# A change to a kernel

A Trainium2 kernel in raw Bass. Each change is traced through the code before it is run; then its result is given, and at the end why.

## The inputs

From the reference program:

~~~python
kernel_name = 'mk_decoder_postln_d2_seqx_r8_5cd9e2'
~~~

The reference program's inputs, by name, type and shape:

~~~text
x: float32 [32, 64, 128]
ctx_1024: float32 [32, 64, 128]
L0_attn_ln1_g: float32 [128]
L0_attn_ln1_b: float32 [128]
L0_attn_ln2_g: float32 [128]
L0_attn_ln2_b: float32 [128]
L0_attn_W1: float32 [128, 512]
L0_attn_b1: float32 [512]
L0_attn_W2: float32 [512, 128]
L0_attn_b2: float32 [128]
L0_xattn_Wq: float32 [128, 128]
L0_xattn_bq: float32 [128]
L0_xattn_Wk: float32 [128, 128]
L0_xattn_bk: float32 [128]
L0_xattn_Wv: float32 [128, 128]
L0_xattn_bv: float32 [128]
L0_xattn_Wo: float32 [128, 128]
L0_xattn_bo: float32 [128]
L0_ffn_wg: float32 [128, 8]
L0_ffn_w1: float32 [8, 128, 512]
L0_ffn_b1: float32 [8, 512]
L0_ffn_w2: float32 [8, 512, 128]
L0_ffn_b2: float32 [8, 128]
L1_attn_W_write: float32 [128, 128]
L1_attn_W_read: float32 [128, 128]
L1_attn_decay: float32 []
L1_attn_log_alpha: float32 []
L1_xattn_w: float32 [128]
L1_xattn_u: float32 [128]
L1_ffn_attention_mask: float32 [4, 1, 512, 512]
L1_ffn_position_ids: int32 [4, 512]
L1_ffn_router_w: float32 [128, 1]
L1_ffn_router_b: float32 [1]
L1_ffn_wq: float32 [128, 128]
L1_ffn_wk: float32 [128, 128]
L1_ffn_wv: float32 [128, 128]
L1_ffn_wo: float32 [128, 128]
L1_ffn_w1: float32 [128, 512]
L1_ffn_w2: float32 [512, 128]
L1_ffn_ln1: float32 [128]
L1_ffn_ln2: float32 [128]
~~~

## The kernel

This version passes the check below. Parts that the changes do not touch are left out, as marked.

~~~python
from contextlib import ExitStack
import numpy as np
import concourse.bass as bass
from concourse import mybir
F32 = mybir.dt.float32
BF16 = mybir.dt.bfloat16
I32 = mybir.dt.int32
ALU = mybir.AluOpType
ACT = mybir.ActivationFunctionType
AX = mybir.AxisListType.X
B, S, D = 32, 64, 128
T = B * S
P = 128
NT = T // P
NQ = NT // 4
H, HD = 16, 8
# ... lines 17 to 19 left out
E, TOPK = 8, 2
CAP = TOPK * ((T + E - 1) // E)
CT = CAP // P
LN_EPS = 1e-5
# ... lines 24 to 27 left out
BPS = P // KEEP
NS = B // BPS
BT = NT // NS
VW = 2 * (HD + 1)
def constants():
    p = np.arange(P)
    pos, seq = p % S, p // S
    k = np.arange(S)
    c = {}
    c["ident"] = np.eye(P)
    c["band"] = np.where(np.abs(pos[:, None] - k[None, :]) <= 32, 0.0, NEG)
    W = 16
# ... lines 40 to 45 stand in the diff
    c["earlier_row"] = p[:, None] < p[None, :]
    c["ones"] = np.ones((P, P))
    c["fold"] = pos[:, None] == k[None]
# ... lines 49 to 58 left out
    c["first_choice"] = np.tile(E - np.arange(E)[None], (P, 1))
    c["rank_base"] = np.tile((P * np.arange(CT))[None], (P, 1))
    c["row"] = p[:, None]
    c["tile_from_1"] = np.tile(1 + np.arange(TOPK * NT)[None], (P, 1))
    c["spare"] = P + TOPK * T + P * np.arange(E * CT)[None] + p[:, None]
    c["slot_base"] = KEEP * ((2 * np.arange(NT)[None] + seq[:, None]) % BPS) + 1
    sp, sk = p % 64, k
    c["slot_block"] = np.where((sp[:, None] // KEEP == sk[None] // KEEP) & (sk[None] % KEEP < NSEL), 0.0, NEG)
    c["inv_freq"] = np.tile((1.0 / np.float32(10000.0) ** (np.arange(0, HD, 2, dtype=np.float32) / np.float32(HD)))[None], (P, 1))
    c["scan_carry"] = np.tile((np.arange(2 * NT) > 0)[None], (P, E))
    at, cols = {}, []
    n = 0
    first = ("ident", "band", "window", "npad", "pad_ceiling", "head_of_row")
    for name in [*first, *(n for n in c if n not in first)]:
        a = c[name]
        a = np.asarray(a, np.float32)
        at[name] = (n, a.shape[1])
# ... lines 76 to 79 left out
def build(nc, io):
    with ExitStack() as ctx:
        def sb(name, shape, dt=F32):
            return ctx.enter_context(nc.sbuf_tensor(name, [P] + shape, dt))
        def sem(name):
            return ctx.enter_context(nc.semaphore(name))
        x_tok = sb("x_tok", [NT, D])
        x_side = sb("x_side", [NT, D])
        work = sb("work", [NT, D])
        xT0 = sb("xT0", [T + 1])
        xT = xT0[:, 1:T + 1]
        ctxT = sb("ctxT", [T])
        q_diag = sb("q_diag", [NT, 2, P])
# ... lines 93 to 111 left out
        mask_bf = sb("mask_bf", [2, S], BF16)
        row_index_bf = sb("row_index_bf", [P], BF16)
        rows = sb("rows", [8, D])
# ... lines 115 to 121 stand in the diff
        wg = sb("wg", [E])
        mw1 = sb("mw1", [E, F])
        mw2 = sb("mw2", [E, FC, D])
# ... lines 125 to 132 left out
        w_pos = sb("w_pos", [2, NT])
        fqkv = sb("fqkv", [3 * D])
        wqkv = sb("wqkv", [3 * D])
# ... lines 136 to 143 stand in the diff
        slot_angle = sb("slot_angle", [2, NS, 4])
        slot_trig = sb("slot_trig", [2, NS, 4])
        routing = sb("routing", [2048])
        ROUTE = {"onehot": 0, "logits": 256, "eq": 384, "gate": 512, "tot": 640, "run": 896, "at": 1152, "m0": 1408,
# ... lines 148 to 155 left out
        token_rows = nc.dram_tensor("token_rows", (T, D), F32, kind="Internal").ap()
        choice_rows = nc.dram_tensor("choice_rows", (TOPK * T + E * CAP, D), F32, kind="Internal").ap()
        def expert_x(e):
            return q_diag[:, 2 * e:2 * e + 2].rearrange("p t g n -> p (t g) n")
# ... lines 160 to 170 left out
        def rope_z(g, which, half):
            at = 3072 + g * 512 + which * 256 + half * P
# ... lines 173 to 185 left out
        def con_at(name):
            a, n = CONST_AT[name]
            return con[:, a:a + n]
        ident = con_at("ident")
        COL = {"bq": 0, "bk": 2, "b1": 4, "u": 8, "w": 9, "ln1": 10, "ln2": 11, "router": 12, "decay": 13,
# ... lines 191 to 194 left out
        bank = ctx.enter_context(nc.psum_tensor("bank", [P, 8, 512], F32))
        s_con = sem("s_con")
        s_x = sem("s_x")
        s_k_in = [sem(f"keys_in{q}") for q in range(NQ)]
        s_quad_in = [sem(f"quad_in{q}") for q in range(NQ)]
        s_q_in = [sem(f"queries_in{q}") for q in range(NQ)]
        s_w = sem("s_w")
        s_out = sem("s_out")
        s_setup = sem("s_setup")
        stage_end = sem("stage_end")
        s_dve = sem("s_dve")
        s_pool = sem("s_pool")
        s_act = sem("s_act")
        s_pe = sem("s_pe")
        def names(stage, *what):
            return {n: sem(f"{stage}_{n}") for n in what}
# ... lines 211 to 224 left out
        ATT = ("spread", "scores", "shifted", "exp", "transposed", "evacuated", "weighted", "taken", "max", "pad")
        att = {s: names(s, *ATT[:n]) for s, n in (("self", len(ATT) - 2), ("cross", len(ATT)), ("slots", len(ATT) - 2))}
        LNS = ("stats", "rstd", "y", "yT", "yT_out")
# ... lines 228 to 233 stand in the diff
        ln["ln1"]["banks"] = ln["ln3"]["banks"] = (7,)
        ln["ln5"]["banks"], ln["ln6"]["banks"], ln["ln7"]["banks"] = (3,), (4,), (5,)
        s_h, s_hT, s_o = (sem(n) for n in ("ffn_h", "ffn_hT", "ffn_out"))
        s_mh, s_mhT, s_mo = (sem(n) for n in ("moe_h", "moe_hT", "moe_out"))
        s_norm1 = names("norm1", "summed", "shift")
        s_side, s_shift = sem("s_side"), sem("s_shift")
        s_kv, s_q, s_v_free, s_k_free, s_q_free = (sem(n) for n in ("s_kv", "s_q", "s_v_free", "s_k_free", "s_q_free"))
        s_oT, s_oTs, s_wo = sem("s_oT"), sem("s_oTs"), sem("s_wo")
        s_r = names("route", "logits", "chosen", "ranks", "gap", "exp", "slots", "rows", "hot", "hot2", "found")
        s_moe = names("experts", "zeroed", "stored", "turned", "xT", "out")
        s_moe_in = [sem(f"moe_in{e}") for e in range(E)]
        s_moe_st = [sem(f"moe_placed{i}") for i in (0, 1)]
        s_lin = names("lin", "w", "w_sb", "consts", "one_plus", "scores", "masked", "v", "v_sb", "read", "taken", "gated", "added")
        s_rec = names("rec", "ready", "rates", "exp", "ekv", "sum", "tok", "taken", "scan", "exp_k")
        s_sel = names("sel", "weights", "wcol", "rows", "ranked", "sel", "half", "half_sb", "gathered", "turned", "selT", "back", "share", "kept", "out")
# ... lines 249 to 259 stand in the diff
            return bank[:, 6 + i % 2, 0:H * (HD + 1)].rearrange("p (h e) -> p h e", e=HD + 1)
        def att_spread(pool, s, n, before=None, after=None, mult=nc.gpsimd.tensor_tensor, first=0):
            hm = con_at("head_of_row")[:, None, :, None].to_broadcast([P, 2, HG, S])
            for i in range(first, n):
                if before:
                    before(i)
                if i >= 2:
                    pool.wait_ge(s["scores"], i - 1)
                mult(k_heads[:, i % 2], k_comp[:, i, :, None, :].to_broadcast([P, 2, HG, S]),
# ... lines 269 to 275 stand in the diff
                                     start=True, stop=True)
            def put_mask(bk):
                nc.tensor.matmul(bank[:, bk, :], mask_lhs, mask_of(bk // 2), start=True, stop=True)
            def scores(i):
                if have_q:
                    have_q(i)
                if seed:
# ... lines 283 to 292 left out
                for g in (0, 1):
                    for rg in (0, 1):
                        r = slice(64 * rg, 64 * rg + 64)
                        last = nc.tensor.matmul(bank[:, 2 * (i % 2) + rg, g * 256:(g + 1) * 256], q_diag[r, i, g],
# ... lines 297 to 307 left out
            def weigh(i):
                if have_v:
                    have_v(i)
                pe.wait_ge(s["evacuated"], i + 1)
                if i >= 2:
                    pe.wait_ge(s["taken"], i - 1)
                for hp in range(H // 2):
                    for b in (0, 1):
                        at = hp * P + b * S
                        last = nc.tensor.matmul(bank[b * S:(b + 1) * S, 6 + i % 2, hp * VW:(hp + 1) * VW],
                                                probsT[:, i % 2, at:at + S], v_pair[:, 2 * i + b, hp],
                                                start=True, stop=True)
                last.then_inc(s["weighted"], 1)
            keep_streaming(fill[0])
# ... lines 322 to 336 stand in the diff
        def att_act(act, s, n, pad, beside=None, also=None):
            def evac(i):
                act.wait_ge(s["transposed"], i + 1)
                if i >= 2:
                    act.wait_ge(s["weighted"], i - 1)
                nc.scalar.copy(probsT[:, i % 2], bank[:, 4:6, :].rearrange("p a n -> p (a n)")).then_inc(s["evacuated"], 1)
            for i in range(n):
                if i >= 1:
                    evac(i - 1)
                if pad:
                    act.wait_ge(s["max"], i + 1)
                    if i >= 4:
                        act.wait_ge(s["taken"], i - 3)
                    nc.scalar.activation(pad_exp[:, i % 4], neg_max0[:, i % 4], ACT.Exp).then_inc(s["pad"], 1)
                act.wait_ge(s["shifted"], i + 1)
                nc.scalar.activation(probs[:, i % 2], probs[:, i % 2], ACT.Exp).then_inc(s["exp"], 1)
                if also:
                    also(i)
            if beside:
                beside()
            evac(n - 1)
        def att_dve(dve, s, n, pad, link, also=None, beside=None):
            def step(i, j):
                if i is not None:
                    m, capped = neg_max[:, i % 2], neg_cap[:, i % 2]
                    sc = bank[:, 2 * (i % 2):2 * (i % 2) + 2, :].rearrange("p a (h k) -> p (a h) k", k=S)
                    dve.wait_ge(s["scores"], i + 1)
                    have_m = link.mark(nc.vector.tensor_reduce(m, sc, AX, ALU.max, negate=True))
                if j is not None:
                    d, r = denom[:, j % 2], r_denom[:, j % 2]
                    sums = o_view(j)[:, :, HD]
                    dve.wait_ge(s["weighted"], j + 1)
                    if pad:
                        dve.wait_ge(s["pad"], j + 1)
                        have_d = link.mark(nc.vector.scalar_tensor_tensor(
                            d, pad_exp[:, j % 4], con_at("npad"), sums, ALU.mult, ALU.add))
                    else:
                        have_r = link.mark(nc.vector.reciprocal(r, sums))
                if i is not None:
                    link.wait(have_m)
                    if pad:
                        if i >= 4:
                            dve.wait_ge(s["pad"], i - 3)
                        nc.vector.tensor_scalar(neg_max0[:, i % 4], m, 0.0, None, ALU.min).then_inc(s["max"], 1)
                        have_m = link.mark(nc.vector.tensor_scalar(capped, m, con_at("pad_ceiling"), None, ALU.min))
                        m = capped
                if j is not None and pad:
                    link.wait(have_d)
                    have_r = link.mark(nc.vector.reciprocal(r, d))
                if i is not None:
                    link.wait(have_m)
                    if i >= 2:
                        dve.wait_ge(s["transposed"], i - 1)
                    nc.vector.tensor_tensor(head_view(probs[:, i % 2]), sc, m[:, :, None].to_broadcast([P, H, S]),
                                            ALU.add).then_inc(s["shifted"], 1)
                if j is not None:
                    link.wait(have_r)
                    nc.vector.tensor_tensor(work[:, j].rearrange("p (h d) -> p h d", d=HD), o_view(j)[:, :, 0:HD],
                                            r[:, :, None].to_broadcast([P, H, HD]), ALU.mult).then_inc(s["taken"], 1)
                if also:
                    also(i if i is not None else j + 3)
            for i in range(n + 3):
                if beside and i == n + 2:
                    beside()
                step(i if i < n else None, i - 3 if i >= 3 else None)
        def ln_stats(s, t):
            def f(link):
                link(nc.vector.bn_stats(stats[:, t], work[:, t]))
                nc.vector.bn_aggr(mv[:, t], stats[:, t]).then_inc(s["stats"], 1)
            return f
        def ln_apply(dve, s, t, out):
            dve.wait_ge(s["rstd"], s["quads"] + t // 4 + 1)
            return nc.vector.tensor_scalar(out, work[:, t], mv[:, t, 0:1], rstd[:, t:t + 1], ALU.subtract, ALU.mult)
        def ln_dve(dve, s, link, head, tail, lag=8):
# ... lines 411 to 422 left out
        def rstd_of(pool, s, q, link, eps=LN_EPS):
            t = 4 * q
            pool.wait_ge(s["stats"], s["tiles"] + t + 4)
            link(nc.gpsimd.tensor_scalar(var_e[:, t:t + 4], mv[:, t:t + 4, 1], eps, None, ALU.add))
            nc.gpsimd.tensor_tensor(rstd[:, t:t + 4], var_e[:, t:t + 4], neg_half[:, t:t + 4], ALU.pow).then_inc(s["rstd"], 1)
        def ln_pool(pool, s, link, eps=LN_EPS):
            for q in range(NQ):
                rstd_of(pool, s, q, link, eps)
        def ln_pe(pe, s, quad, src, other=None):
            banks = s.get("banks", (6, 7))
            bk = banks[quad % len(banks)] if other is None else other
            if s["quads"] + quad >= len(banks):
                pe.wait_ge(s["yT_out"], s["quads"] + quad + 1 - len(banks))
            for j in range(4):
                t = 4 * quad + j
                pe.wait_ge(s["y"], s["tiles"] + t + 1)
                last = nc.tensor.transpose(bank[:, bk, j * P:(j + 1) * P], src[:, t], ident)
            last.then_inc(s["yT"], 1)
        def ln_act(act, s, quad, other=None):
            act.wait_ge(s["yT"], s["quads"] + quad + 1)
            banks = s.get("banks", (6, 7))
# ... lines 444 to 450 stand in the diff
                 (fqkv[:, :], "fqkv"), (fwo[:, :], "L1_ffn_wo"), (fw1[:, :], "L1_ffn_w1"), (fw2[:, :, :], "fw2"))
        N_W = len(LOADS) + 1
# ... lines 453 to 458 left out
        def _(sp):
            sp.dma_start(con[:, 0:CON_FIRST], io["const"][:, 0:CON_FIRST]).then_inc(s_con, 16)
            for q in range(NQ):
                sp.dma_start(k_comp[:, 4 * q:4 * q + 4], io["k_self"][:, 4 * q:4 * q + 4]).then_inc(s_k_in[q], 16)
                sp.dma_start(q_diag[:, 4 * q:4 * q + 4], io["q_self"][:, 4 * q:4 * q + 4]).then_inc(s_q_in[q], 16)
                sp.dma_start(v_pair[:, 8 * q:8 * q + 8], io["v_self"][:, 8 * q:8 * q + 8]).then_inc(s_quad_in[q], 16)
                if q == 1:
                    sp.dma_start(x_tok[:, :, :], io["x"]).then_inc(s_x, 16)
# ... lines 467 to 470 left out
            sp.dma_start(choice_rows[0:TOPK * T, :].rearrange("(n p) d -> p n d", p=P),
# ... lines 472 to 474 left out
            for q in range(NQ):
                sp.wait_ge(ln["ln4"]["y"], ln["ln4"]["tiles"] + 4 * q + 4)
                sp.dma_start(token_rows[q * 512:(q + 1) * 512, :].rearrange("(n p) d -> p n d", p=P),
                             x_tok[:, 4 * q:4 * q + 4]).then_inc(s_moe["stored"], 16)
# ... lines 479 to 481 left out
            for q in range(NQ):
                for k, dst in ((0, x_side[:, 4 * q:4 * q + 4]), (1, k_comp[:, 4 * q:4 * q + 4].rearrange("p t g s -> p t (g s)"))):
                    at = k * T + q * 512
                    sp.dma_start(dst, choice_rows[at:at + 512, :].rearrange("(n p) d -> p n d", p=P)).then_inc(s_quad_in[q], 16)
            for q in range(NQ):
# ... lines 487 to 490 left out
                sp.dma_start(io["out"][:, 4 * q:4 * q + 4], x_tok[:, 4 * q:4 * q + 4]).then_inc(s_out, 16)
# ... lines 492 to 494 left out
        def _(pool):
            link = Chain(pool, s_pool)
            tt, ts = nc.gpsimd.tensor_tensor, nc.gpsimd.tensor_scalar
# ... lines 498 to 504 left out
            def norm1(i):
# ... lines 506 to 508 left out
                if 0 <= t < NT:
                    pool.wait_ge(att["self"]["taken"], t + 1)
                    tt(work[:, t], work[:, t], x_tok[:, t], ALU.add).then_inc(s_norm1["summed"], 1)
                if i % 4 == 3 and 0 <= (i - 11) // 4 < NQ:
                    rstd_of(pool, ln["ln1"], (i - 11) // 4, link)
# ... lines 514 to 517 left out
                if i % 4 == 2 and 0 <= q < NQ:
                    own = with_b2[:, 4 * q:4 * q + 4]
                    pool.wait_ge(ln["ln1"]["y"], 4 * q + 4)
                    link(tt(own, x_side[:, 4 * q:4 * q + 4], rows[:, 0:1].to_broadcast([P, 4, D]), ALU.mult))
                    tt(own, own, rows[:, 4:5].to_broadcast([P, 4, D]), ALU.add).then_inc(s_side, 1)
                    link(tt(x_tok[:, 4 * q:4 * q + 4], x_tok[:, 4 * q:4 * q + 4], rows[:, 3:4].to_broadcast([P, 4, D]), ALU.add))
# ... lines 524 to 547 stand in the diff
                r = slice(8 * c, 8 * c + 8)
                tt(slot_hot[:, r], room_bf[:, r, :, None].to_broadcast([P, 8, E, 2 * CT]),
                   told_bf[:, r].rearrange("p n j c -> p n (j c)")[:, :, None, :].to_broadcast([P, 8, E, 2 * CT]),
# ... lines 551 to 561 left out
            for e in range(E):
                pool.wait_ge(s_moe["out"], e + 1)
                for j in range(CT):
                    at = e * CT + j
                    if e == E - 1:
                        pool.wait_ge(s_moe["out"], e + j + 1)
                    nc.gpsimd.indirect_dma_start(
                        out=choice_rows[:, :], out_offset=bass.IndirectOffsetOnAxis(ap=place[:, 1, at:at + 1], axis=0),
# ... lines 570 to 572 left out
            def add_first(q):
                pool.wait_ge(s_lin["gated"], q)
                side = x_side[:, 4 * q:4 * q + 4]
                tt(side, side, x_tok[:, 4 * q:4 * q + 4], ALU.add).then_inc(s_lin["added"], 1)
# ... lines 577 to 611 left out
        def _(pe):
            mm, tr = nc.tensor.matmul, nc.tensor.transpose
# ... lines 614 to 618 left out
            def turn_first(k):
                if k == 0:
                    pe.wait_ge(att["self"]["shifted"], NT - 1)
                    ln_pe(pe, ln["ln1"], 0, x_side, 1)
            att_pe(pe, att["self"], NT, ident_bf[:, :], mb(0), True,
                   lambda i: pe.wait_ge(s_q_in[i // 4], 16), lambda i: pe.wait_ge(s_quad_in[i // 4], 16),
                   turn_first, fill=(8, 2, 8))
            pe.wait_ge(att["self"]["taken"], NT)
            def project(w, src, bk, q):
                sv = src[:, q * 512:(q + 1) * 512].rearrange("p (t b s) -> p t b s", b=2, s=S)
                for g in (0, 1):
                    for rg, b in RG_B:
                        at = rg * 64 + g * 32
                        last = mm(bank[rows_of(rg, b), bk, g * 256:(g + 1) * 256], w[:, at:at + 32],
                                  sv[:, :, b, :], start=True, stop=True)
                return last
            def keys_values(q):
                if q >= 1:
                    pe.wait_ge(s_v_free, q)
                    pe.wait_ge(s_k_free, q)
                project(wk, ctxT, 5, q)
                for j in range(8):
                    at = (8 * q + j) * S
                    for h in (0, 1):
                        last = mm(bank[h * 64:(h + 1) * 64, 6, j * 64:(j + 1) * 64], ctxT[:, at:at + S],
                                  wv[:, :].rearrange("p (a h e) -> p a h e", h=2, e=HD)[:, :, h], start=True, stop=True)
                last.then_inc(s_kv, 1)
            pe.wait_ge(s_w, 16 * N_W)
            for q in range(NQ):
                pe.wait_ge(ln["ln1"]["yT_out"], q + 1)
                for f in range(FC):
                    if q >= 1:
                        pe.wait_ge(s_hT, FC * (q - 1) + f + 1)
                    mm(bank[:, f], aw1[:, f * P:(f + 1) * P], xT[:, q * 512:(q + 1) * 512], start=True, stop=True)\
                        .then_inc(s_h, 1)
# ... lines 654 to 659 stand in the diff
                for j in range(4):
                    for f in range(FC):
# ... lines 662 to 677 stand in the diff
            def logits(q):
                pe.wait_ge(ln["ln4"]["yT_out"], ln["ln4"]["quads"] + q + 1)
                for t in range(4 * q, 4 * q + 4):
                    last = mm(bank[:, 0, t * E:(t + 1) * E], xT[:, t * P:(t + 1) * P], wg[:, :], start=True, stop=True)
                return last
            def turn_out(q):
                if q >= 2:
                    pe.wait_ge(s_oTs, q - 1)
                pe.wait_ge(att["cross"]["taken"], 4 * q + 4)
# ... lines 687 to 689 left out
            def project_out(q):
                pe.wait_ge(s_oTs, q + 1)
                for j in range(4):
                    last = mm(cols4(2 + q, j), masked(q)[:, j * P:(j + 1) * P], wo[:, :], start=True, stop=True)
                last.then_inc(s_wo, 1)
            def beside(k):
                pe.wait_ge(att["cross"]["shifted"], NT - 1 + k)
                if k == 0:
                    turn_out(0)
                    turn_out(1)
# ... lines 700 to 706 stand in the diff
            turn_out(3)
            project_out(3)
            for q in range(NQ):
                ln_pe(pe, ln["ln4"], q, x_tok)
# ... lines 711 to 717 left out
            mm(bank[:, 0, 0:256], con_at("earlier_row"), oh, start=True, stop=True).then_inc(s_r["ranks"], 1)
            mm(bank[:, 1, 0:256], con_at("ones"), oh, start=True, stop=True).then_inc(s_r["ranks"], 1)
            for n in range(TOPK * NT):
# ... lines 721 to 723 left out
                last = mm(bank[:, 4, 0:E * 2 * CT], rank_hot[:, n], slot_hot[:, n].rearrange("p e c -> p (e c)"),
# ... lines 725 to 728 left out
            mm(bank[:, 2, 0:P], wcomb[:, 0:P], wcomb[:, 2 * P:3 * P], start=True, stop=True).then_inc(s_lin["w"], 1)
            pe.wait_ge(s_lin["w_sb"], 2)
            def turn_in(e):
                pe.wait_ge(s_moe_in[e], 16 * CT)
                if e >= 2:
                    pe.wait_ge(s_moe["xT"], e - 1)
# ... lines 735 to 737 left out
            def hidden(e):
                pe.wait_ge(s_moe["xT"], e + 1)
                for f in range(FC):
                    if e >= 1:
                        pe.wait_ge(s_mhT, FC * (e - 1) + f + 1)
                    mm(bank[:, f], mw1[:, e, f * P:(f + 1) * P], probs[:, e % 2, 0:512], start=True, stop=True).then_inc(s_mh, 1)
# ... lines 744 to 792 left out
            def gather_mask(q):
                pe.wait_ge(s_sel["half_sb"], q + 1)
                if q == 0:
                    pe.wait_ge(ln["ln6"]["yT_out"], NQ)
# ... lines 797 to 801 left out
            for w in range(NQ + 3):
                q = w - 3
                if q >= 0:
                    pe.wait_ge(ln["ln7"]["yT_out"], q + 1)
# ... lines 806 to 811 left out
                if q < NQ:
# ... lines 813 to 818 left out
                    pe.wait_ge(ln["ln5"]["yT_out"], ln["ln5"]["quads"] + q + 1)
                    for j in range(4):
                        at = (4 * q + j) * P
                        last = mm(cols4(0, j), xT0[:, at:at + P], xT[:, at:at + P], start=True, stop=True)
                    last.then_inc(s_lin["scores"], 1)
                    for j in range(4):
                        at = (4 * q + j) * P
# ... lines 826 to 892 left out
            pe.wait_ge(att["slots"]["taken"], NS)
# ... lines 894 to 917 left out
            for g in range(NS):
                for f in range(FC):
                    at = 1024 + f * 256 + g * P
# ... lines 921 to 930 left out
        def _(act):
            link = Chain(act, s_act)
            A, cp = nc.scalar.activation, nc.scalar.copy
            def norm1(t):
                act.wait_ge(s_norm1["shift"], t // 4 + 1)
                A(x_side[:, t], work[:, t], ACT.Identity, bias=var_e[:, t:t + 1], scale=rstd[:, t:t + 1])\
                    .then_inc(ln["ln1"]["y"], 1)
# ... lines 938 to 940 left out
            def turned1(q, other=None):
                act.wait_ge(ln["ln1"]["yT"], q + 1)
                A(xT[:, q * 512:(q + 1) * 512], bank[:, 7 if other is None else other, :], ACT.Identity, bias=col("ln1_b"),
                  scale=col("ln1_g")).then_inc(ln["ln1"]["yT_out"], 1)
# ... lines 945 to 947 left out
            att_act(act, att["self"], NT, False, first_turned, also=lambda i: i >= 12 and norm1(i - 12))
            norm1_quad(1)
            act.wait_ge(s_moe["zeroed"], 16)
            def keys_out(q):
                act.wait_ge(s_kv, q + 1)
                for g in (0, 1):
                    last = A(k_comp[:, 4 * q:4 * q + 4, g, :],
                             bank[:, 5, g * 256:(g + 1) * 256].rearrange("p (t s) -> p t s", s=S),
                             ACT.Identity, bias=cols[:, COL["bk"] + g:COL["bk"] + g + 1])
                last.then_inc(s_k_free, 1)
            for q in range(NQ):
                if q >= 2:
                    act.wait_ge(s_o, 4 * (q - 1))
                for f in range(FC):
                    act.wait_ge(s_h, FC * q + f + 1)
                    A(hT[:, q % 2, f], bank[:, f], ACT.Relu, bias=cols[:, COL["b1"] + f:COL["b1"] + f + 1]).then_inc(s_hT, 1)
                if q + 2 < NQ:
                    norm1_quad(q + 2)
# ... lines 966 to 989 stand in the diff
                ln_act(act, ln["ln4"], q)
            act.wait_ge(s_r["gap"], 1)
            A(route("e", NT), route("e", NT), ACT.Exp).then_inc(s_r["exp"], 1)
            link(A(col("t"), col("decay"), ACT.Exp, scale=-1.0))
            A(col("t3"), col("log_alpha"), ACT.Exp).then_inc(s_lin["consts"], 1)
            A(col("ed"), col("w"), ACT.Exp, scale=-1.0)
            A(col("eg"), col("w"), ACT.Exp).then_inc(s_rec["rates"], 1)
            act.wait_ge(s_lin["one_plus"], 1)
            link(A(col("log_gamma"), col("t2"), ACT.Ln))
            link(nc.scalar.mul(col("log_gamma"), col("log_gamma"), -1.0))
            A(decay[:, :], con_at("decay_steps"), ACT.Exp, scale=col("log_gamma")).then_inc(s_lin["consts"], 1)
# ... lines 1001 to 1004 left out
            def input_out(e):
# ... lines 1006 to 1008 left out
                cp(probs[:, e % 2, 0:512], bank[:, 6 + e % 2]).then_inc(s_moe["xT"], 1)
            input_out(0)
            for e in range(E):
                if e >= 2:
                    act.wait_ge(s_mo, e - 1)
                for f in range(FC):
                    act.wait_ge(s_mh, FC * e + f + 1)
                    A(hT[:, e % 2, f], bank[:, f], ACT.Relu, bias=mb1[:, e, f:f + 1]).then_inc(s_mhT, 1)
# ... lines 1017 to 1035 left out
            for w in range(NQ + 2):
# ... lines 1037 to 1051 left out
                if 0 <= q < NQ:
                    ln_act(act, ln["ln6"], q)
                    k = xT[:, q * 512:(q + 1) * 512]
                    act.wait_ge(ln["ln6"]["yT_out"], q + 1)
# ... lines 1056 to 1058 left out
                    A(seqs(rec_b(q, 2))[:, :, 2:S], seqs(k)[:, :, 1:S - 1], ACT.Exp, scale=-1.0).then_inc(s_rec["scan"], 1)
                    A(rec_b(q, 0), k, ACT.Exp).then_inc(s_rec["exp_k"], 1)
                    A(rec_b(q, 3), k, ACT.Exp, bias=col("u")).then_inc(s_rec["exp"], 1)
# ... lines 1062 to 1074 left out
            A(slot_trig[:, :, :, :], slot_angle[:, :, :, :], ACT.Sin).then_inc(s_slot["trig"], 1)
            act.wait_ge(s_slot["pe"], 2)
            cp(hT_flat[:, 512:768].rearrange("p (g n) -> p g n", g=NS), bank[:, 1:3, 2 * D:3 * D]).then_inc(s_slot["act"], 1)
            act.wait_ge(s_slot["pe"], 3)
            cp(q_diag[:, 0:NS].rearrange("p t g n -> p (t g n)"), bank[:, 3])
            cp(k_comp[:, 0:NS].rearrange("p t g n -> p (t g n)"), bank[:, 4, 0:256]).then_inc(s_slot["keys"], 1)
# ... lines 1081 to 1086 left out
            A(hT_flat[:, 1024:2048], bank[:, 1:3, :].rearrange("p a n -> p (a n)"), ACT.Gelu_apprx_tanh).then_inc(s_slot["act"], 1)
# ... lines 1088 to 1094 left out
        def _(dve):
            link = Chain(dve, s_dve)
            tt, ts, stt, cp = nc.vector.tensor_tensor, nc.vector.tensor_scalar, nc.vector.scalar_tensor_tensor, nc.vector.tensor_copy
# ... lines 1098 to 1101 left out
            s1, told = ln["ln1"], {}
            def norm1(i):
# ... lines 1104 to 1108 left out
                if 0 <= t < NT:
                    link.wait(told[t])
                    nc.vector.bn_aggr(mv[:, t], stats[:, t]).then_inc(s1["stats"], 1)
                q = (i - 12) // 4
                if i % 4 == 0 and 0 <= q < NQ:
                    r = slice(4 * q, 4 * q + 4)
                    dve.wait_ge(s1["rstd"], q + 1)
                    stt(var_e[:, r], mv[:, r, 0], -1.0, rstd[:, r], ALU.mult, ALU.mult).then_inc(s_norm1["shift"], 1)
                if i == 14:
                    dve.wait_ge(s_w, 16 * N_W)
                    dve.wait_ge(s_x, 16)
# ... lines 1120 to 1126 stand in the diff
                for t in tiles:
                    link.wait(summed[t % 4])
                    n.append(link.mark(nc.vector.bn_stats(stats[:, t], work[:, t])))
# ... lines 1130 to 1132 left out
            def sum_quad(q):
                tiles = range(4 * q, 4 * q + 4)
                dve.wait_ge(s_side, q + 1)
                dve.wait_ge(s_o, 4 * q + 4)
                told_quad(ln["ln2"], q, [link.mark(tt(work[:, t], bank[:, 4, (t % 4) * P:(t % 4 + 1) * P],
                                                      with_b2[:, t], ALU.add)) for t in tiles])
                dve.wait_ge(ln["ln2"]["stats"], 4 * q + 4)
                return [link.mark(stt(work[:, t], work[:, t], mv[:, t, 0:1], rows[:, 2], ALU.subtract, ALU.mult)) for t in tiles]
            def second_norm(q, centred):
                tiles = range(4 * q, 4 * q + 4)
                dve.wait_ge(ln["ln2"]["rstd"], q + 1)
                n = []
                for t in tiles:
                    link.wait(centred[t % 4])
                    n.append(link.mark(stt(work[:, t], work[:, t], rstd[:, t:t + 1], x_tok[:, t], ALU.mult, ALU.add)))
                told_quad(ln["ln3"], q, n)
            def third_norm(q):
                for t in range(4 * q, 4 * q + 4):
                    ln_apply(dve, ln["ln3"], t, x_tok[:, t]).then_inc(ln["ln3"]["y"], 1)
            def values_out(q):
                dve.wait_ge(s_kv, q + 1)
                for b in (0, 1):
                    r = slice(64 * b, 64 * b + 64)
                    last = tt(v_pair[r, 8 * q:8 * q + 8, :, b * (HD + 1):b * (HD + 1) + HD],
                              bank[r, 6].rearrange("p (j a e) -> p j a e", a=H // 2, e=HD),
                              rows[r, 5].rearrange("p (a h e) -> p a h e", h=2, e=HD)[:, None, :, b]
                              .to_broadcast([64, 8, H // 2, HD]), ALU.add)
# ... lines 1160 to 1177 stand in the diff
                for t in range(4 * q - 4, 4 * q):
                    ln_apply(dve, ln["ln4"], t, x_tok[:, t]).then_inc(ln["ln4"]["y"], 1)
# ... lines 1180 to 1183 left out
            link(cp(row_index_bf[:, :], con_at("row_index")))
            lg, eq = v3("logits"), v3("eq")
            first = con_at("first_choice")[:, None, :].to_broadcast([P, NT, E])
# ... lines 1187 to 1189 left out
            for k in (0, 1):
# ... lines 1191 to 1193 left out
                link(tt(eq, eq, first, ALU.mult))
# ... lines 1195 to 1203 left out
            link(ts(route("m0", NT), route("e", NT), 1.0, None, ALU.add))
            link(nc.vector.reciprocal(route("m0", NT), route("m0", NT)))
            link(tt(route("m1", NT), route("e", NT), route("m0", NT), ALU.mult))
            tot, run, at = route("tot", 256), route("run", 256), route("at", 256)
# ... lines 1208 to 1226 left out
            link(nc.vector.tensor_reduce(route("at", n), by_tile(2), AX, ALU.add))
# ... lines 1228 to 1240 left out
            a, late, own = route("tot", E * CT), route("run", E * CT), route("at", E * CT)
# ... lines 1242 to 1248 left out
            tt(place[:, 1], own, a, ALU.add).then_inc(s_r["slots"], 1)
            dve.wait_ge(s_lin["consts"], 1)
            link(ts(col("half_alpha"), col("t3"), 0.5, None, ALU.mult))
            ts(col("t2"), col("t"), 1.0, None, ALU.add).then_inc(s_lin["one_plus"], 1)
# ... lines 1253 to 1286 left out
            def shift(s, q):
                r = slice(4 * q, 4 * q + 4)
                dve.wait_ge(s["rstd"], s["quads"] + q + 1)
                stt(var_e[:, r], mv[:, r, 0], -1.0, rstd[:, r], ALU.mult, ALU.mult).then_inc(s_shift, 1)
            def norm(name, q):
# ... lines 1292 to 1296 left out
                for t in range(4 * q, 4 * q + 4):
                    ln_apply(dve, s, t, x_tok[:, t]).then_inc(s["y"], 1)
# ... lines 1299 to 1323 left out
            def recurrence(q):
# ... lines 1325 to 1339 left out
                tt(m, bb, xT[:, q * 512:(q + 1) * 512], ALU.add).then_inc(s_rec["sum"], 1)
            gt, tie, ge = route("gt", NT), route("tie", NT), route("ge", NT)
            def weigh(q):
                dve.wait_ge(s_sel["weights"], q + 1)
                ts(w_pos[:, 0, 4 * q:4 * q + 4], bank[:, 6, 4 * q:4 * q + 4], col("router_b"), None, ALU.add).then_inc(s_sel["wcol"], 1)
            def rank(q):
# ... lines 1346 to 1361 left out
                for t in range(4 * q, 4 * q + 4):
                    ts(sel(t), con_at("row_index"), gt[:, t:t + 1], None, ALU.is_equal).then_inc(s_sel["sel"], 1)
# ... lines 1364 to 1368 left out
                ts(ge[:, r], ge[:, r], float(NSEL), 1.0, ALU.is_gt, ALU.add).then_inc(s_sel["share"], 1)
# ... lines 1370 to 1420 left out
            ts(k, k, -1.0, float(np.pi / 2), ALU.mult, ALU.add).then_inc(s_slot["angle"], 1)
# ... lines 1422 to 1472 left out
            for q in range(BY_ACT, NQ):
                dve.wait_ge(s["rstd"], s["quads"] + q + 1)
                for t in range(4 * q, 4 * q + 4):
                    ts(x_tok[:, t], back(t), mv[:, t, 0:1], rstd[:, t:t + 1], ALU.subtract, ALU.mult).then_inc(s["y"], 1)
            end_stage(dve, 1)
def lay_out(i):
# ... lines 1479 to 1481 left out
    a["x"] = x.reshape(NT, P, D).transpose(1, 0, 2)
    xr = x.reshape(NT, 2, S, 2, 2, 32).transpose(3, 1, 5, 0, 4, 2)
    a["k_self"] = xr.reshape(P, NT, 2, S)
    k = a["k_self"].reshape(2, 2, 32, NT, 2, S)
    q = np.zeros((2, 2, 32, NT, 2, 2, S), np.float32)
    for b in (0, 1):
        q[:, b, :, :, :, b] = k[:, b]
    a["q_self"] = q.reshape(P, NT, 2, P)
    v = np.zeros((2, S, B, H // 2, 2, HD + 1), np.float32)
    for h in (0, 1):
        v[h, :, :, :, h, 0:HD] = x.reshape(B, S, H // 2, 2, HD)[:, :, :, h].transpose(1, 0, 2, 3)
        v[h, :, :, :, h, HD] = 1.0
    a["v_self"] = v.reshape(P, B, H // 2, VW)
    a["ctxT"] = c.reshape(T, D).T
    a["rows"] = np.tile(np.stack([f(n) for n in ("L0_attn_ln1_g", "L0_attn_ln1_b", "L0_attn_ln2_g", "L0_attn_ln2_b",
                                                 "L0_attn_b2", "L0_xattn_bv", "L0_xattn_bo", "L0_xattn_bo")])[None], (P, 1, 1))
    one = lambda n: np.broadcast_to(f(n).reshape(1, 1), (P, 1))
    two = lambda n: np.broadcast_to(f(n).reshape(2, 2, 32).transpose(0, 2, 1)[:, None], (2, 2, 32, 2)).reshape(P, 2)
    a["cols"] = np.concatenate([two("L0_xattn_bq"), two("L0_xattn_bk"), f("L0_attn_b1").reshape(FC, P).T,
                                f("L1_xattn_u")[:, None], f("L1_xattn_w")[:, None], f("L1_ffn_ln1")[:, None],
                                f("L1_ffn_ln2")[:, None], f("L1_ffn_router_w"), one("L1_attn_decay"),
                                one("L1_attn_log_alpha"), one("L1_ffn_router_b"),
# ... lines 1504 to 1510 stand in the diff
    a["mw2"] = f("L0_ffn_w2").reshape(E, FC, P, D).transpose(2, 0, 1, 3)
    a["mb1"] = f("L0_ffn_b1").reshape(E, FC, P).transpose(2, 0, 1)
# ... lines 1513 to 1515 left out
    m = np.zeros((2, S, 3, 2, S), np.float32)
# ... lines 1517 to 1519 left out
    a["seq_mask"] = m.reshape(P, 3, P)
    pos = f("L1_ffn_position_ids")[:, :S]
    a["pos"] = pos[np.minimum(np.arange(B), len(pos) - 1)].reshape(NT, P).T
    by_row_group = lambda w: w.reshape(D, 2, 2, 32).transpose(0, 2, 1, 3).reshape(D, D)
    a["fqkv"] = np.concatenate([by_row_group(f("L1_ffn_wq")), by_row_group(f("L1_ffn_wk")), f("L1_ffn_wv")], 1)
    a["L1_ffn_wo"], a["L1_ffn_w1"] = f("L1_ffn_wo"), f("L1_ffn_w1")
    a["fw2"] = f("L1_ffn_w2").reshape(FC, P, D).transpose(1, 0, 2)
# ... lines 1527 to 1537 left out
~~~

## The check

Each version is built for the chip and then run in the instruction-level simulator with its race detector on. The run must end, and the outputs must be finite and agree with the reference within bounds. A version can fail by a data race, a semaphore race, a deadlock, NaN or inf, wrong values, a read of memory that it has not written, or a refusal by the build. The simulator fills memory that was never written with NaN and refuses most reads of bytes that still belong to an earlier tile.

## Change 1, to the kernel above

~~~diff
--- before.py
+++ after.py
@@ -40,6 +40,7 @@
     ok = (k[None] <= pos[:, None]) & (k[None] >= pos[:, None] - (W - 1)) & (k[None] <= 2 * pos[:, None] - (W - 1))
     c["window"] = np.where(ok, 0.0, NEG)
     npad = np.where(pos < W - 1, np.minimum(pos + 1, W - 1 - pos), 0)
+    c["own_half"] = (p // 32 % 2)[:, None] == np.arange(2)[None]
     c["npad"] = npad[:, None]
     c["pad_ceiling"] = np.where(npad > 0, 0.0, -NEG)[:, None]
     c["head_of_row"] = ((p % 32)[:, None] // HD == np.arange(HG)[None])
@@ -115,7 +116,6 @@
         cols = sb("cols", [64])
         aw1 = sb("aw1", [F])
         aw2 = sb("aw2", [FC, D])
-        wq = sb("wq", [D])
         wk = sb("wk", [D])
         wv = sb("wv", [D])
         wo = sb("wo", [D])
@@ -136,8 +136,9 @@
         fwo = sb("fwo", [D])
         fw1 = sb("fw1", [F])
         fw2 = sb("fw2", [FC, D])
-        slot_x0 = sb("slot_x0", [NS, D])
-        slot_x = sb("slot_x", [NS, D])
+        slots_x = sb("slots_x", [2, NS, D])
+        slot_x0, slot_x = slots_x[:, 0], slots_x[:, 1]
+        wq_own = slots_x[:, :, :, :].rearrange("p a g d -> p (a g) d")
         slot_wp = sb("slot_wp", [2 * NS])
         slot_mask = sb("slot_mask", [NS, S])
         slot_s = sb("slot_s", [8])
@@ -228,6 +229,8 @@
         norm_sems = names("norm", *LNS)
         ln = {s: {**norm_sems, "tiles": NT * i, "quads": NQ * i}
               for i, s in enumerate(("ln1", "ln3", "ln4", "ln5", "ln8"))}
+        ln["ln1"]["y"] = sem("norm1_y")
+        Y_FROM = NT
         ln["ln2"] = {**names("norm2", "stats", "rstd"), "tiles": 0, "quads": 0}
         for s in ("ln6", "ln7"):
             ln[s] = {**names(s, *LNS), "tiles": 0, "quads": 0}
@@ -249,11 +252,10 @@
         s_slot = names("slot", "squares", "rms", "hn", "pe", "act", "angle", "trig", "rope", "keys", "values", "mask")
         block = ctx.enter_context(nc.Block())
         RG_B = ((0, 0), (0, 1), (1, 0), (1, 1))
+        QUERY_BANKS = ((2, 3), (5, 7), (6, 7), (7, 7))
         def rows_of(rg, b):
             at = 64 * rg + 32 * b
             return slice(at, at + 32)
-        def own_q(rg, b, t, n):
-            return q_diag[rows_of(rg, b), t:t + n, :, 64 * b:64 * b + 64]
         def head_view(ap):
             return ap.rearrange("p (h k) -> p h k", k=S)
         def o_view(i):
@@ -269,7 +271,7 @@
                                         hm, ALU.mult).then_inc(s["spread"], 1)
                 if after:
                     after(i)
-        def att_pe(pe, s, n, mask_lhs, mask_of, seed, have_q=None, have_v=None, beside=None, after_first=None, fill=(0, 0, 0)):
+        def att_pe(pe, s, n, mask_lhs, mask_of, seed, have_q=None, have_v=None, beside=None, also=None, late=None, fill=(0, 0, 0)):
             def keep_streaming(n):
                 for _ in range(n):
                     nc.tensor.matmul(bank[:, 7, :], ident_bf[:, :], mask_bf[:, 0, None, :].to_broadcast([P, 8, S]),
@@ -322,15 +324,17 @@
             for i in range(n + 2):
                 if i < n:
                     scores(i)
-                if after_first and i == 0:
-                    after_first()
+                if also:
+                    also(i)
                 if i < 2:
                     keep_streaming(fill[1 + i])
                 if beside and i == n:
                     beside(0)
                 if beside and i == n + 1:
                     beside(1)
-                if i >= 2:
+                if late is not None and i == late + 1:
+                    weigh(i - 3)
+                if i >= 2 and i != late:
                     weigh(i - 2)
                 if 1 <= i <= n:
                     turn(i - 1)
@@ -444,7 +448,7 @@
             nc.scalar.copy(xT[:, quad * 512:(quad + 1) * 512],
                            bank[:, banks[quad % len(banks)] if other is None else other, :]).then_inc(s["yT_out"], 1)
         LOADS = ((rows[:, :, :], "rows"), (cols[:, 0:18], "cols"), (aw1[:, :], "L0_attn_W1"),
-                 (aw2[:, :, :], "L0_attn_W2"), (wq[:, :], "wq"), (wk[:, :], "wk"), (wv[:, :], "wv"),
+                 (aw2[:, :, :], "L0_attn_W2"), (wq_own, "wq_own"), (wk[:, :], "wk"), (wv[:, :], "wv"),
                  (wo[:, :], "wo"), (wg[:, :], "L0_ffn_wg"), (ctxT[:, :], "ctxT"), (mw1[:, :, :], "mw1"),
                  (mw2[:, :, :, :], "mw2"), (mb1[:, :, :], "mb1"), (mb2[:, :, :], "mb2"),
                  (wcomb[:, 0:2 * P], "w_read_write"), (seq_mask[:, :, :], "seq_mask"), (pos_i[:, :], "pos"),
@@ -524,24 +528,26 @@
             att_spread(pool, att["self"], NT, keys_here, norm1)
             for i in range(NT, 2 * NT):
                 norm1(i)
-            for q in range(NQ + 1):
-                if q < NQ:
-                    rstd_of(pool, ln["ln2"], q, link)
-                if q == NQ:
-                    pool.wait_ge(s_k_free, 1)
-                    att_spread(pool, att["cross"], 1)
+            for q in range(NQ):
                 if q >= 1:
                     rstd_of(pool, ln["ln3"], q - 1, link)
+                rstd_of(pool, ln["ln2"], q, link)
+                if q == 1:
+                    pool.wait_ge(s_k_free, 1)
+                if q >= 2:
+                    att_spread(pool, att["cross"], q - 1, first=q - 2)
             def cross_keys(i):
                 if i % 4 == 0:
                     pool.wait_ge(s_k_free, i // 4 + 1)
             def add_bo(i):
+                if i == 2:
+                    rstd_of(pool, ln["ln3"], NQ - 1, link)
                 q = i - 2
                 if 0 <= q < NQ:
                     pool.wait_ge(ln["ln3"]["y"], ln["ln3"]["tiles"] + 4 * q + 4)
                     tt(x_side[:, 4 * q:4 * q + 4], x_tok[:, 4 * q:4 * q + 4], rows[:, 6:7].to_broadcast([P, 4, D]),
                        ALU.add).then_inc(s_side, 1)
-            att_spread(pool, att["cross"], NT, cross_keys, add_bo, first=1)
+            att_spread(pool, att["cross"], NT, cross_keys, add_bo, first=2)
             ln_pool(pool, ln["ln4"], link)
             pool.wait_ge(s_r["rows"], 1)
             for c in range(TOPK * NT // 8):
@@ -654,6 +660,8 @@
                 if q + 1 < NQ:
                     ln_pe(pe, ln["ln1"], q + 1, x_side)
                 keys_values(q)
+                if q == NQ - 1:
+                    ln_pe(pe, ln["ln3"], 1, x_tok)
                 pe.wait_ge(s_hT, FC * q + FC)
                 if q >= 1:
                     pe.wait_ge(ln["ln2"]["stats"], 4 * q)
@@ -662,16 +670,40 @@
                         last = mm(cols4(4, j), hT[:, q % 2, f, j * P:(j + 1) * P], aw2[:, f],
                                   start=f == 0, stop=f == FC - 1)
                     last.then_inc(s_o, 1)
+                if q == NQ - 2:
+                    ln_pe(pe, ln["ln3"], 0, x_tok)
+            def half_queries(q, b):
+                sv = xT[:, q * 512:(q + 1) * 512].rearrange("p (t b s) -> p t b s", b=2, s=S)
+                for g in (0, 1):
+                    last = mm(bank[:, QUERY_BANKS[q][b], g * 256:(g + 1) * 256], wq_own[:, 2 * g + b], sv[:, :, b, :],
+                              start=True, stop=True)
+                last.then_inc(s_q, 1)
             def queries(q):
-                ln_pe(pe, ln["ln3"], q, x_tok)
-                if q >= 2:
-                    pe.wait_ge(s_q_free, q - 1)
                 pe.wait_ge(ln["ln3"]["yT_out"], ln["ln3"]["quads"] + q + 1)
-                project(wq, xT, 2 + q % 2, q).then_inc(s_q, 1)
-            for q in range(NQ - 1):
-                queries(q)
+                half_queries(q, 0)
+                half_queries(q, 1)
+            queries(0)
+            pe.wait_ge(s_k_free, NQ)
+            queries(1)
+            def late_queries(i):
+                if i == 0:
+                    pe.wait_ge(s_q_free, 4)
+                    ln_pe(pe, ln["ln3"], 2, x_tok)
+                if i == 1:
+                    queries(2)
+                if i == 2:
+                    pe.wait_ge(s_q_free, 6)
+                    ln_pe(pe, ln["ln3"], 3, x_tok)
+                if i == 3:
+                    pe.wait_ge(ln["ln3"]["yT_out"], ln["ln3"]["quads"] + NQ)
+                    half_queries(3, 0)
+                    pe.wait_ge(s_q_free, 7)
+                    half_queries(3, 1)
+                if i == 4:
+                    pe.wait_ge(s_q_free, 8)
             def cross_queries(i):
-                pe.wait_ge(s_q_free, 1 if i == 0 else NQ)
+                if i % 4 == 0:
+                    pe.wait_ge(s_q_free, 2 * (i // 4) + 2)
                 if i == 1:
                     pe.wait_ge(s_k_free, NQ)
                     pe.wait_ge(s_v_free, NQ)
@@ -700,7 +732,7 @@
                 else:
                     project_out(0)
             att_pe(pe, att["cross"], NT, ident_bf[:, :], mb(1), True, cross_queries, beside=beside,
-                   after_first=lambda: queries(NQ - 1), fill=(0, 0, 6))
+                   also=late_queries, late=3)
             project_out(1)
             turn_out(2)
             project_out(2)
@@ -966,24 +998,31 @@
                 if q + 1 < NQ:
                     turned1(q + 1)
                 keys_out(q)
-            def queries_out(q):
-                ln_act(act, ln["ln3"], q)
-                act.wait_ge(s_q, q + 1)
-                for rg, b in RG_B:
-                    r = rows_of(rg, b)
-                    for g in (0, 1):
-                        last = A(own_q(rg, b, 4 * q, 4)[:, :, g],
-                                 bank[r, 2 + q % 2, g * 256:(g + 1) * 256].rearrange("p (t s) -> p t s", s=S),
-                                 ACT.Identity, bias=cols[r, COL["bq_scaled"] + g:COL["bq_scaled"] + g + 1], scale=HD ** -0.5)
+                if q >= NQ - 2:
+                    ln_act(act, ln["ln3"], q - NQ + 2)
+            def queries_out(q, b):
+                act.wait_ge(s_q, 2 * q + b + 1)
+                for g in (0, 1):
+                    at = COL["bq_scaled"] + 2 * b + g
+                    last = A(q_diag[:, 4 * q:4 * q + 4, g, 64 * b:64 * b + 64],
+                             bank[:, QUERY_BANKS[q][b], g * 256:(g + 1) * 256].rearrange("p (t s) -> p t s", s=S),
+                             ACT.Identity, bias=cols[:, at:at + 1], scale=HD ** -0.5)
                 last.then_inc(s_q_free, 1)
-            for q in range(NQ):
-                queries_out(q)
+            for q in (0, 1):
+                for b in (0, 1):
+                    queries_out(q, b)
+            def late_queries_out(i):
+                if i in (0, 2):
+                    ln_act(act, ln["ln3"], 2 + i // 2)
+                if i in (1, 3):
+                    for b in (0, 1):
+                        queries_out(2 + i // 2, b)
             def turned_out(q):
                 act.wait_ge(s_oT, q + 1)
                 if q >= 2:
                     act.wait_ge(s_wo, q - 1)
                 cp(masked(q), bank[:, q % 2]).then_inc(s_oTs, 1)
-            att_act(act, att["cross"], NT, True, lambda: turned_out(0))
+            att_act(act, att["cross"], NT, True, lambda: turned_out(0), late_queries_out)
             for q in range(1, NQ):
                 turned_out(q)
             for q in range(NQ):
@@ -1120,7 +1159,9 @@
             att_dve(dve, att["self"], NT, False, link, norm1)
             for i in range(NT + 3, NT + 11):
                 norm1(i)
-            ts(cols[:, COL["bq_scaled"]:COL["bq_scaled"] + 2], cols[:, 0:2], HD ** -0.5, None, ALU.mult)
+            for b in (0, 1):
+                at = COL["bq_scaled"] + 2 * b
+                ts(cols[:, at:at + 2], cols[:, 0:2], con_at("own_half")[:, b:b + 1], HD ** -0.5, ALU.mult, ALU.mult)
             def told_quad(s, q, summed):
                 tiles = range(4 * q, 4 * q + 4)
                 n = []
@@ -1160,18 +1201,23 @@
                 last.then_inc(s_v_free, 1)
             for q in range(NQ):
                 values_out(q)
-                c = sum_quad(q)
+                centred = sum_quad(q)
                 if q >= 1:
                     third_norm(q - 1)
-                second_norm(q, c)
-            third_norm(NQ - 1)
+                if q < NQ - 1:
+                    second_norm(q, centred)
+            def last_norms(i):
+                if i == 0:
+                    second_norm(NQ - 1, centred)
+                if i == 1:
+                    third_norm(NQ - 1)
             def projected(q):
                 r = slice(4 * q, 4 * q + 4)
                 dve.wait_ge(s_wo, q + 1)
                 dve.wait_ge(s_side, NQ + q + 1)
                 n = link.mark(tt(work[:, r], bank[:, 2 + q].rearrange("p (t n) -> p t n", n=P), x_side[:, r], ALU.add))
                 told_quad(ln["ln4"], q, [n] * 4)
-            att_dve(dve, att["cross"], NT, True, link, beside=lambda: projected(0))
+            att_dve(dve, att["cross"], NT, True, link, last_norms, beside=lambda: projected(0))
             for q in range(1, NQ + 1):
                 if q < NQ:
                     projected(q)
@@ -1504,7 +1550,12 @@
                                 f("L0_attn_ln1_g")[:, None], f("L0_attn_ln1_b")[:, None]], 1)
     a["L0_attn_W1"] = f("L0_attn_W1")
     a["L0_attn_W2"] = f("L0_attn_W2").reshape(FC, P, D).transpose(1, 0, 2)
-    for n, m in (("wq", "L0_xattn_Wq"), ("wk", "L0_xattn_Wk"), ("wv", "L0_xattn_Wv"), ("wo", "L0_xattn_Wo")):
+    w = f("L0_xattn_Wq").T.reshape(D, 2, 2, 32)
+    own = np.zeros((D, 2, 2, 2, 2, 32), np.float32)
+    for b in (0, 1):
+        own[:, :, b, :, b] = w.transpose(0, 2, 1, 3)
+    a["wq_own"] = own.reshape(D, 4, P)
+    for n, m in (("wk", "L0_xattn_Wk"), ("wv", "L0_xattn_Wv"), ("wo", "L0_xattn_Wo")):
         a[n] = f(m).T
     a["L0_ffn_wg"] = f("L0_ffn_wg")
     a["mw1"] = f("L0_ffn_w1").transpose(1, 0, 2)
~~~

### Trace

1. Hunks in order.
- Constants: new "own_half", [P,2], placed before "npad"; it is not in `first`.
- SBUF: `wq` ([D]) is dropped; `slots_x` [2,NS,D] replaces `slot_x0` and `slot_x`, and `wq_own` is a view of all of it.
- Semaphores: `ln["ln1"]["y"] = sem("norm1_y")`, and `Y_FROM = NT`.
- `QUERY_BANKS` uses banks 2, 3, 5, 6, 7; `own_q` is removed.
- `att_pe`: `after_first` becomes `also` and `late`; one weigh is deferred.
- LOADS: `wq_own` for `wq`.
- Pool: rstd order changes, cross key spreads move into the loop, the last ln3 rstd moves into `add_bo`.
- PE: ln3 transposes 0 and 1 enter the FFN loop; queries are built per half, with quads 2 and 3 inside cross attention.
- ACT: ln3 evacuations 0 and 1 enter the loop; `queries_out(q, b)`; late quads go through `also`.
- DVE: four `bq_scaled` columns; the last norms go through `also`.
- Host: `wq_own` layout.

2. Constant and view. "own_half" lies outside the names in `first`. Is it there before DVE reads it? DVE executes `dve.wait_ge(s_w, 16 * N_W)` at i == 14 of `norm1`, ahead of the `bq_scaled` ops, and N_W is one more than LOADS. The DMA for the remaining constants is on an unprinted line, so its semaphore cannot be confirmed. The operand is an fp32 [P,1] scalar, which the Trainium skill's VectorE page allows along with an immediate.

3. `wq_own` shape. T = 2048 and NT = 16. The view `hT_flat[:, 512:768]` split as (g n) with g=NS, filled from two banks of 128 columns, gives NS = 2. So `wq_own` is [P,4,128], matching `own.reshape(D, 4, P)`. Column index 2g+b agrees with own's axes (g, b, then the 128 columns). SBUF does not grow: 512 bytes are freed and two constant columns are added.

4. `att_pe` for self attention. `turn_first` is passed positionally as `beside`, and that position is unchanged; `late` is None, so `i != late` is always true. Self attention keeps its order.

5. The new ln1 semaphore. Each entry is built as `{**norm_sems, "tiles": NT * i, "quads": NQ * i}`, a separate dict, so the assignment changes only ln1. Writers of ln1's y: ACT's `.then_inc(ln["ln1"]["y"], 1)`, 16 times, now on norm1_y. Readers: Pool's `pool.wait_ge(ln["ln1"]["y"], 4 * q + 4)` and `ln_pe` with tiles = 0, so t+1 from 1 to 16. These agree.

6. What of the others sharing y: ln3, ln4, ln5 and ln8? ln3 keeps tiles = NT = 16. Before the change the shared y already stood at 16 from ln1 when ln3 began. After it, y starts at 0, and `third_norm` adds one per tile: at most 16 in all. Is the offset corrected anywhere? `Y_FROM = NT` looks meant for that, but no added line uses it, and lines outside the diff cannot use a name that did not exist before. `ln_pe` still reads `pe.wait_ge(s["y"], s["tiles"] + t + 1)`, and `add_bo` still reads `ln["ln3"]["tiles"] + 4 * q + 4`. Could a left-out line add 16 to y? In the old version y would then have run 16 ahead of its waits, whereas ln1's 16 increments account exactly for ln3's offset.

7. Run to the first ln3 transpose. PE in its FFN loop, at the end of q = 2 (`if q == NQ - 2`), calls `ln_pe(pe, ln["ln3"], 0, x_tok)`. The bank wait is yT_out >= 4+0+1-1 = 4, met by ln1's four evacuations, the last by ACT's `turned1(3)` at its q = 2. Then for t = 0 the wait is y >= 17.

8. Supply of y at that point. DVE q=0: `sum_quad(0)`, `second_norm(0)`. q=1: `sum_quad(1)` with s_o 8, `third_norm(0)`, giving y = 4, then `second_norm(1)`. q=2: s_o 12 arrives because PE finished the q=2 matmuls; `third_norm(1)` gives y = 8, then `second_norm(2)`. q=3: `values_out(3)` waits `s_kv` >= 4, which PE issues only at its own q = 3, behind the stuck wait. So y stays at 8, against 17.

9. Might Pool block those norms earlier, making the reordering the cause? Pool q=1 does ln3 rstd 0 after `second_norm(0)`, then ln2 rstd 1, then waits s_k_free >= 1, given by ACT's `keys_out(0)`. Pool q=2 does ln3 rstd 1, ln2 rstd 2, then spread 0. Each wait has a supplier that does not depend on Pool's later work, so the reorder is sound. At q=3 Pool issues ln3 rstd 2 and then waits for ln2 stats 16, which need DVE's `sum_quad(3)`.

10. ACT in that state. At q = 2, after `keys_out(2)`, it runs `ln_act(act, ln["ln3"], 0)`, which waits yT >= 5; PE increments yT only after its four transposes. ACT is blocked on PE, PE on y, DVE on PE, and Pool on DVE. Other increments of y, from ln4 onward, require cross attention, which PE has not reached. The cycle is closed. Even all 16 ln3 increments would leave the first wait, 17, unmet.

11. Remaining places, briefly. Query quads 0 and 1 use banks 2, 3, 5, 7, and the added `pe.wait_ge(s_k_free, NQ)` covers ACT's reads of bank 5. Quad 3 uses bank 7 twice, with `pe.wait_ge(s_q_free, 7)` between. `late=3` skips weigh(1) at i=3 and does it at i=4 before weigh(2), so no tile is lost. All of this lies after the hang. The early Pool spread writes `k_heads` after self attention, which `norm1` finished with `pool.wait_ge(att["self"]["taken"], t + 1)`.

12. Weighing. The shortage in steps 6 to 8 is arithmetic and holds on every schedule: the first ln3 wait wants 17 from a semaphore that can hold no more than 8 there. Nothing printed before it shows a race or an illegal operand; the unprinted constant load and COL layout remain unknown but are weaker. The forecast is a hang, with PE at the end of q = 2 in the FFN loop.

Verdict before the run: it deadlocks (chance of passing: 3 in 100).

### Result

The version deadlocked.

~~~text
DeadlockException: Deadlock detected!
simulate(): machine quiescent with 25 timeline(s) still parked — deadlock:
  core 0 I-1468: parked on SemWait { wait: SyncWait { sync_type: semaphore, id: 150, ant_name: Some("norm_y"), wait_mode: sem_ge_imm, wait_value: Some(17), wait_reg: None }, receive_overhead_ns: 29 }
  core 0 I-266: parked on SemWait { wait: SyncWait { sync_type: semaphore, id: 154, ant_name: Some("norm2_stats"), wait_mode: sem_ge_imm, wait_value: Some(16), wait_reg: None }, receive_overhead_ns: 35 }
[cut]
~~~

## Trying a fix

Steps 6 to 8 found the fault: I-1468 waits norm_y >= 17, while norm1_y took ln1's 16 increments. The cut message's norm2_stats wait for 16 is Pool's, downstream. Resharing y restores every offset, also those on left-out lines; `tiles` must remain for the shared stats.

A second cycle lies behind it, which step 11 passed over. At i = 3 PE's `late_queries` waits s_q_free >= 7 before `turn(2)`. ACT gives 7 only in `late_queries_out(3)`, after `evac(2)`, which waits transposed >= 3, likely one increment per turn. To stay at i = 3, the second half therefore needs a bank free without ACT's seventh increment. Bank 6 is free once `taken` reaches 1, and DVE's step 3 supplies that from scores 4 and weighted 1.

~~~diff
--- before.py
+++ after.py
@@ -230,6 +230,4 @@
         ln = {s: {**norm_sems, "tiles": NT * i, "quads": NQ * i}
               for i, s in enumerate(("ln1", "ln3", "ln4", "ln5", "ln8"))}
-        ln["ln1"]["y"] = sem("norm1_y")
-        Y_FROM = NT
         ln["ln2"] = {**names("norm2", "stats", "rstd"), "tiles": 0, "quads": 0}
         for s in ("ln6", "ln7"):
@@ -253,5 +251,5 @@
         block = ctx.enter_context(nc.Block())
         RG_B = ((0, 0), (0, 1), (1, 0), (1, 1))
-        QUERY_BANKS = ((2, 3), (5, 7), (6, 7), (7, 7))
+        QUERY_BANKS = ((2, 3), (5, 7), (6, 7), (7, 6))
         def rows_of(rg, b):
             at = 64 * rg + 32 * b
@@ -698,5 +696,5 @@
                     pe.wait_ge(ln["ln3"]["yT_out"], ln["ln3"]["quads"] + NQ)
                     half_queries(3, 0)
-                    pe.wait_ge(s_q_free, 7)
+                    pe.wait_ge(att["cross"]["taken"], 1)
                     half_queries(3, 1)
                 if i == 4:
~~~

With y shared, the first ln3 wait of 17 is met by ln1's 16 plus `third_norm(0)`. Pool's ln1 waits order those ACT increments before DVE's. At i = 3 PE reaches `turn(2)`, ACT passes `evac(2)` and evacuates both halves, and s_q_free >= 8 guards banks 6 and 7 before the next weighings. The left-out COL layout, aliases of buffers under the early spreads, and the constant load remain risks. Chance of passing: 72 in 100.

The patched version passed the check.

The run confirms that both changes together end the hang with matching outputs; the version was not run on a chip. The patch cures the fault. Resharing `y` was not tested without the bank change, so the second cycle is not proven; "likely one increment per turn" was a guess at left-out lines. It gives up ln1's own counter and makes the last query half wait for DVE's first `taken`. Subtracting 16 in every `y` wait of ln3, ln4, ln5 and ln8 was another place.

## Why change 1 failed

The rule comes from the code: an offset counts earlier increments of one semaphore, so offset and increments must stay on the same one. Before the change every stage in that list shared `norm_sems`, and ln1's increments filled ln3's offset.

The second rule, for the cycle that no run showed alone: a wait inside a pipelined trip needs a supplier that does not first wait for something that the waiting engine issues only after that wait, in the same trip or a later one. Before the change, ACT finished its query evacuations before it entered cross attention, so none of them stood behind an `evac`.

A chip would hang too: the Trainium skill's page on debugging hangs names unsatisfiable semaphore waits as a cause.

The trace in hindsight. Step 6 decided it, with the counts in steps 7 and 8; recounted, they hold. The result bears out step 9's Pool wait, "ln2 stats 16", which the message prints, and step 6's doubt whether a left-out line adds 16 to y: none does.

Step 11 is incomplete: "with `pe.wait_ge(s_q_free, 7)` between" looked at the bank and not at where ACT posts the seventh increment, a likely second deadlock that the trace missed. The patched version lacks that wait, since the second half goes to bank 6 behind `taken`.

Step 2 left the load of the remaining constants open because its lines are unprinted; the patched version's matching outputs give no sign of a fault there.

To carry over. When a stage is moved off a shared counting semaphore, recompute every later stage's start offset on it. When a wait is put inside a software-pipelined loop, check that its supplier does not first wait, directly or through another engine, for something that the waiting engine issues only after that wait.
